# A change to a kernel

A Trainium2 kernel in raw Bass. Each change is traced through the code before it is run; then its result is given, and at the end why.

## The inputs

From the reference program:

~~~python
kernel_name = 'mk_perceiver_d1_seqx_r2_f409d2'
~~~

The reference program's inputs, by name, type and shape:

~~~text
x: float32 [32, 32, 1024]
ctx_2048: float32 [32, 257, 1024]
mask_BxS2_bk0: bool [32, 257]
L0_attn_Wq: float32 [1024, 1024]
L0_attn_Wk: float32 [1024, 1024]
L0_attn_Wv: float32 [1024, 1024]
L0_attn_Wo: float32 [1024, 1024]
L0_ffn_w_gate: float32 [4096, 1024]
L0_ffn_w_up: float32 [4096, 1024]
L0_ffn_w_down: float32 [1024, 4096]
~~~

## The kernel

This version passes the check below. Parts that the changes do not touch are left out, as marked.

~~~python
from contextlib import ExitStack
import concourse.bass as bass
from concourse import mybir
ALU = mybir.AluOpType
ACT = mybir.ActivationFunctionType
AX = mybir.AxisListType
F32 = mybir.dt.float32
F32R = mybir.dt.float32r
U8 = mybir.dt.uint8
P = 128
B, S, D, M = 32, 32, 1024, 257
MB = M // P * P
MT = MB // P
NT = B * S // P
BT = P // S
KD = D // P
HALF = 512
UNIT = 2048
H, DK = 16, 64
HG = 4
NG = H // HG
FT = HG * DK // P
# ... lines 23 to 30 left out
RING = 3
KP = KD // 2
SC, PT, RO = 4, 5, 6
# ... lines 34 to 41 left out
def build(nc, x_in, ctx_in, w_in, block_in, mask_in, ext_in, ext_t_in, out):
    stack = ExitStack()
    with stack:
        offsets = {}
        def sb(where, name, shape, dt=F32):
            offsets[name] = nc.sbuf_base
            return where.enter_context(nc.sbuf_tensor(name, shape, dt))
        def sb_at(name, over, at, shape, dt=F32):
            return nc.alloc_sbuf_tensor_at(name, shape, dt, offset=offsets[over] + at)
        def sem(name):
            return stack.enter_context(nc.semaphore(name))
        x = sb(stack, "x", [P, NT, D])
        xn = [sb(stack, f"xn{i}", [P, D]) for i in range(2)]
        ident = sb(stack, "ident", [P, P])
        causal = sb(stack, "causal", [P, S])
# ... lines 57 to 69 left out
        ctx0 = sb(a, "ctx0", [P, BT, 2, MT, HALF])
        ctx2 = sb(a, "ctx2", [P, BT, 2, MT, HALF])
        cT = [sb(a, f"cT{i}", [P, BT, 2, MB]) for i in range(RING)]
        ctx1 = sb(a, "ctx1", [P, BT, 2, MT, HALF])
        ctx = [ctx0, ctx1, ctx2]
        xt = sb(a, "xt", [P, KD, P])
# ... lines 76 to 78 left out
        extT = sb(a, "extT", [P, KD, B])
# ... lines 80 to 89 left out
        xT_hi = [None, sb(stack, "xT_hi1", [P, KD, HALF], F32R)]
        xT_lo = [None, sb(stack, "xT_lo1", [P, KD, HALF], F32R)]
        xT_hi[0] = sb(stack, "xT_hi0", [P, KD, HALF], F32R)
        xT_lo[0] = sb(stack, "xT_lo0", [P, KD, HALF], F32R)
        raw.append(sb(stack, "raw1", [P, UNIT]))
        w_hi.append(sb(stack, "w_hi1", [P, UNIT], F32R))
        w_lo.append(sb(stack, "w_lo1", [P, UNIT], F32R))
        raw += [sb(stack, f"raw{i}", [P, UNIT]) for i in (2, 3)]
        s = ExitStack()
        qT = sb(s, "qT", [P, FT, NT * P])
        kT = sb(s, "kT", [P, FT, NT * P])
        v = sb(s, "v", [P, NT, HG * DK])
        att = [sb(s, f"att{i}", [P, 2, 2, S]) for i in range(2)]
        att_p = [sb(s, f"att_p{i}", [P, HG, S]) for i in range(2)]
        att_z = [sb(s, f"att_z{i}", [P, HG, P]) for i in range(2)]
# ... lines 105 to 113 stand in the diff
        h_hi = sb(stack, "h_hi", [P, 2, NT * P], F32R)
        h_lo = sb(stack, "h_lo", [P, 2, NT * P], F32R)
        spare = sb(stack, "spare", [P, 3, BLK])
        K4 = 4 * HALF
        t3_hi = sb_at("t3_hi", "raw0", 0, [P, K4], F32R)
        t3_lo = sb_at("t3_lo", "raw1", 0, [P, K4], F32R)
        t2_raw = sb_at("t2_raw", "w_lo0", 0, [P, K4])
        t4_raw = sb_at("t4_raw", "w_lo1", 0, [P, K4])
        t1_top = sb_at("t1_top", "xT_hi1", 0, [P, K4])
        t1_raw = sb_at("t1_raw", "xT_lo1", 0, [P, K4])
        KB = 1024
        block_at = [("raw3", 0), ("raw3", 4 * KB), ("raw2", 0), ("raw2", 4 * KB), ("w_hi2", 0), ("w_hi2", 4 * KB),
                    ("h_hi", 0)]
        b_hi = [sb_at(f"b_hi{i}", o, at, [P, BLK], F32R) for i, (o, at) in enumerate(block_at)]
        b_lo = [sb_at(f"b_lo{i}", o, at + 2 * KB, [P, BLK], F32R) for i, (o, at) in enumerate(block_at)]
        raw_at = [("spare", 0), ("spare", 2 * KB), ("spare", 4 * KB), ("xn0", 2 * KB), ("w_lo2", 0), ("w_lo2", 2 * KB)]
        blk = [sb_at(f"blk{i}", o, at, [P, BLK]) for i, (o, at) in enumerate(raw_at)]
# ... lines 131 to 136 left out
        ps = stack.enter_context(nc.psum_tensor("ps", [P, 8, HALF], F32))
# ... lines 138 to 173 left out
        xn_ready = sem("xn_ready")
        xn_odd_ready = sem("xn_odd_ready")
        xt_psum = sem("xt_psum")
        xt_hi_done = sem("xt_hi_done")
        xt_ready = sem("xt_ready")
        q_done = sem("q_done")
        k_done = sem("k_done")
        v_done = sem("v_done")
        q_kept = sem("q_kept")
        k_kept = sem("k_kept")
        v_kept = sem("v_kept")
        att_done = sem("att_done")
        att_read = sem("att_read")
        att_top_ready = sem("att_top_ready")
        att_exp = sem("att_exp")
# ... lines 189 to 196 stand in the diff
        wo_free = sem("wo_free")
        gu_done = sem("gu_done")
        silu_done = sem("silu_done")
        h_done = sem("h_done")
        h_hi_done = sem("h_hi_done")
        h_ready = sem("h_ready")
        down_done = sem("down_done")
        down_added = sem("down_added")
        t_raw = sem("t_raw")
        t_hi_done = sem("t_hi_done")
        t_own = sem("t_own")
        t_ready = sem("t_ready")
        blk_full = [sem(f"blk_full{i}") for i in range(RAW_SLOTS)]
        sum_done = sem("sum_done")
# ... lines 211 to 223 left out
        def sg(half):
            return xn[0][:, half * HALF:(half + 1) * HALF]
        def gf(half):
            return xn[1][:, half * HALF:(half + 1) * HALF]
        block = stack.enter_context(nc.Block())
        def by_act(c):
            return 3 if c % KP < 2 else 2
        def act_before(c):
            return c // KP * 10 + (0, 3, 6, 8)[c % KP]
        def dve_before(c):
            return c * BT - act_before(c)
        ROW_BANKS = (6, 6, 0, 2, 6, 0, 2, 2)
        def by_act_row(t):
            return t == 0 or t % 2 == 1
        def row_count(t):
            return sum(by_act_row(i) == by_act_row(t) for i in range(t + 1))
        TURN_BANKS = (2, 2, 2, 2, 2, 2, 2, 6)
# ... lines 241 to 247 stand in the diff
        Y = 4
        X = 0
        DOWN_BANKS = (X, Y, X, Y, X, Y, X)
        DOWN_STARTS = (True, True, False, True, False, False, False)
        ADD_TO = ((0, 0), (0, 0), (0, 1), (1, 1), (1, 1), (0, 1), (1, 0))
        ADDED_TWICE = {1: 0, 4: 3, 5: 2}
        def part_of_x(place, q):
            half, col = ADD_TO[place]
            return x[:, half * 4 + 2 * q:half * 4 + 2 * q + 2, col * HALF:(col + 1) * HALF]
        def added(c, place, q):
            return c * ADDS + (FIRST_ADDS - ADDS + 2 * place + q + 1)
        def w_slot(n):
            return (n if n < 14 else 14 + 2 * (n - 14)) % BLOCK_SLOTS
        def h_slot(k):
# ... lines 262 to 266 left out
        def hidden(tensor, part):
            i, j = part
            return tensor[:, i, j * HALF:(j + 1) * HALF]
# ... lines 270 to 272 left out
        def _(sync):
# ... lines 274 to 297 left out
            def blocks(c, first, last):
                for j in range(first, last):
# ... lines 300 to 315 left out
            sync.wait_ge(wo_done, NG * NT)
# ... lines 317 to 336 left out
            for place in (1, 4, 5, 6):
                half, col = ADD_TO[place]
                cols = slice(col * HALF, (col + 1) * HALF)
                for i in range(4):
                    t = half * 4 + i
# ... lines 342 to 345 left out
        def _(pool):
            pool.memset(ident[:, :], 0.0).then_inc(const_done, 1)
# ... lines 348 to 350 left out
            pool.affine_select(out=ident[:, :], in_=ident[:, :], compare_op=ALU.not_equal, fill=1.0,
                               base=0, pattern=[[-1, P]], channel_multiplier=1).then_inc(const_done, 1)
            for b in range(BT):
                q = slice(b * S, (b + 1) * S)
                pool.wait_ge(const_done, 4 + b)
                pool.affine_select(out=causal[q, :], in_=causal[q, :], compare_op=ALU.is_ge,
                                   fill=CAUSAL_FILL, base=0, pattern=[[-1, S]],
# ... lines 358 to 362 left out
            def scales(n, t):
# ... lines 364 to 368 left out
                pool.tensor_tensor(shift[:, t, :], mean_var[:, t, 0:1], rstd[:, t, :], ALU.mult)\
                    .then_inc(mean_scaled, 1)
                pool.wait_ge(mean_scaled, count)
                pool.tensor_scalar(shift[:, t, :], shift[:, t, :], -1.0, 1.0, ALU.mult, ALU.mult)\
                    .then_inc(scale_ready, 1)
            def weights(slot, pair, wslot):
                pool.wait_ge(hi_done, pair + 1)
                pool.tensor_tensor(w_lo[wslot][:, :], raw[slot][:, :], w_hi[wslot][:, :].bitcast(F32),
                                   ALU.subtract).then_inc(split_done[slot], 1)
# ... lines 378 to 387 left out
            pool.wait_ge(wo_free, 1)
            for i in range(2):
                pool.memset(att_z[i][:, :, :], 0.0).then_inc(z_zero, 1)
# ... lines 391 to 401 left out
            def block_split(c, n, src):
                pool.wait_ge(block_hi, (c - 1) * WB + (n + 1))
                slot = w_slot(n)
                pool.tensor_tensor(b_lo[slot][:, :], src[:, :], b_hi[slot][:, :].bitcast(F32),
                                   ALU.subtract).then_inc(block_lo, 1)
            def hidden_split(c, k, src):
                pool.wait_ge(hid_hi, (c - 1) * HB + (k + 1))
                pool.tensor_tensor(b_lo[h_slot(k)][:, :], src, b_hi[h_slot(k)][:, :].bitcast(F32),
                                   ALU.subtract).then_inc(hid_lo_late, 1)
# ... lines 411 to 414 left out
            def unit(c, u):
# ... lines 416 to 420 left out
                combine(s_sum, a21, a22, ALU.add)
# ... lines 422 to 424 left out
                combine(s_sum, s_sum, a11, ALU.subtract)
                combine(a21, a11, a21, ALU.subtract)
# ... lines 427 to 429 left out
                combine(s_sum, a12, s_sum, ALU.subtract)
# ... lines 431 to 433 left out
            def down_unit(c):
# ... lines 435 to 439 left out
                combine(s_sum, b12, b11, ALU.subtract)
                block_split(c, 15, b21)
                pool.wait_ge(sum_done, (c - 1) * 12 + 9)
                combine(t_sum, b22, s_sum, ALU.subtract)
                combine(b12, b22, b12, ALU.subtract)
                block_split(c, 16, t_sum)
                split_before(c, 17)
                combine(t_sum, b21, t_sum, ALU.subtract)
# ... lines 448 to 459 left out
            def hidden_sum(dst, one, other):
                pool.tensor_tensor(dst, one, other, ALU.subtract).then_inc(hid_diff, 1)
            A11, A12, A21, A22 = [hidden(hid, part) for part in ((0, 0), (1, 0), (0, 1), (1, 1))]
# ... lines 463 to 469 left out
        def _(act):
# ... lines 471 to 474 left out
            def next_turned(t):
                act.wait_ge(next_psum, t + 1)
                act.activation(flat(xt[:, 0:4, :]), ps[:, RO, :], ACT.Copy).then_inc(next_act_done, 1)
            def context(t, j):
                c = t * KP + j
                for b in range(by_act(c)):
                    act.wait_ge(c_psum, c * BT + b + 1)
                    act.activation(flat(cT[c % RING][:, b, :, :]), ps[:, b, :], ACT.Copy)\
                        .then_inc(c_act_done, 1)
            def exps(t):
                act.wait_ge(top_ready, t + 1)
                act.activation(prob[:, MC:].rearrange("p (e b) -> p e b", b=B),
                               sc_sb[:, MB:MC].unsqueeze(1).broadcast_to([P, 2, B]), ACT.Exp,
# ... lines 488 to 490 left out
            def probabilities(t):
                act.wait_ge(pt_psum, t + 1)
                act.activation(flat(pT[:, :, :]), ps[:, PT, 0:MB], ACT.Copy)
                act.activation(p_ext[:, :], ps[0:3 * B, PT, MB:MB + P], ACT.Copy).then_inc(pt_hi_done, 1)
# ... lines 495 to 502 left out
            def row_hi(t):
                act.wait_ge(xt_psum, t + 1)
                act.activation(token_tile(xT_hi, t), tile_psum(ps, ROW_BANKS[t]), ACT.Copy)\
                    .then_inc(xt_hi_done, 1)
            def weights(slot, use, wslot):
                act.wait_ge(raw_full[slot], (use + 1) * 16)
                act.activation(w_hi[wslot][:, :], raw[slot][:, :], ACT.Copy).then_inc(hi_done, 1)
# ... lines 510 to 515 left out
            act.activation(ext[:, :], xn[1][0:3 * B, :], ACT.Copy).then_inc(ext_hi_done, 1)
# ... lines 517 to 553 left out
            def turned_hi(n, t):
                act.wait_ge(xt_psum, NT + t + 1)
                act.activation(token_tile(xT_hi, t), tile_psum(ps, TURN_BANKS[t]), ACT.Copy)\
                    .then_inc(xt_hi_done, 1)
            def keep_queries(g, j):
                act.wait_ge(q_done, g * 4 + (j + 1))
                act.activation(qT[:, j % 2, (j // 2) * HALF:(j // 2 + 1) * HALF],
                               ps[:, Q_BANKS[j], :], ACT.Copy, scale=DK ** -0.5).then_inc(q_kept, 1)
            def group(g, last=False):
                def exps(st):
                    act.wait_ge(att_top_ready, g * 8 + (st + 1))
                    rowsof = flat3(att[st % 2])
                    for h in range(HG):
                        ins = act.activation(att_p[st % 2][:, h, :], rowsof[:, h * S:(h + 1) * S], ACT.Exp,
                                             bias=att_neg[st % 2][:, h:h + 1],
                                             accum_out=att_sum[st % 2][:, h:h + 1])
                    ins.then_inc(att_exp, 1)
                def keep_values(t):
                    act.wait_ge(v_done, g * 8 + (t + 1))
                    act.activation(v[:, t, :], ps[:, 5, 0:HG * DK], ACT.Copy).then_inc(v_kept, 1)
                keep_queries(g, 2)
                keep_queries(g, 3)
                pair_split(g, 2)
                act.wait_ge(k_done, g * 4 + 4)
# ... lines 578 to 593 stand in the diff
                        pair_split(g, 4)
                if not last:
                    keep_queries(g + 1, 0)
                    act.wait_ge(wo_done, (g + 1) * NT)
                    pair_split(g, 5)
                    keep_queries(g + 1, 1)
            keep_queries(0, 0)
            keep_queries(0, 1)
            with act.Fori(0, NG - 1) as g:
                group(g)
            group(NG - 1, last=True)
            act.wait_ge(wo_done, NG * NT)
            pair_split(NG - 1, 5)
            turned_hi(2, NT - 2)
            normalise(2, NT - 1)
            turned_hi(2, NT - 1)
            def first_hidden(n):
                k, half = n // 2, n % 2
                act.wait_ge(gu_done, 3 if n == 1 else n + 1)
                act.activation(sg(half), ps[:, 2 * n, :], ACT.Silu).then_inc(silu_done, 1)
                act.wait_ge(h_done, n + 1)
                act.activation(h_hi[:, k, half * HALF:(half + 1) * HALF], gf(half), ACT.Copy)\
                    .then_inc(h_hi_done, 1)
            def turned_sum_hi(n, dst, src):
                act.wait_ge(t_raw, n)
                act.activation(dst, src, ACT.Copy).then_inc(t_hi_done, 1)
            def block_high(c, n):
# ... lines 621 to 629 left out
                act.activation(b_hi[w_slot(n)][:, :], src[:, :], ACT.Copy).then_inc(block_hi, 1)
# ... lines 631 to 634 left out
            def hidden_high(c, k):
# ... lines 636 to 643 left out
                act.activation(b_hi[h_slot(k)][:, :], src, ACT.Copy).then_inc(hid_hi, 1)
            def keep(c, u, i):
# ... lines 646 to 648 left out
                act.activation(kept[i][:, :], ps[:, Y, :], ACT.Copy).then_inc(part_kept, 1)
# ... lines 650 to 653 left out
            def chunk(c, last=False):
# ... lines 655 to 696 left out
                if not last:
# ... lines 698 to 712 left out
            turned_sum_hi(3, flat(xT_hi[1][:, 0:4, :]), t1_raw[:, :])
# ... lines 714 to 722 left out
            chunk(NC - 1, last=True)
        @block.tensor
        def _(pe):
            def three(dst, stat, moving, start, stop):
                pe.matmul(dst, stat[0], moving[0], start=start, stop=False)
                pe.matmul(dst, stat[0], moving[1], start=False, stop=False)
                return pe.matmul(dst, stat[1], moving[0], start=False, stop=stop)
            def turn(src, banks):
                for k in range(KD):
                    mm = pe.transpose(ps[:, banks + k // 4, (k % 4) * P:(k % 4 + 1) * P],
                                      src[:, k * P:(k + 1) * P], ident[:, :])
                return mm
# ... lines 735 to 741 left out
            def context(t, j):
# ... lines 743 to 745 left out
                for b in range(BT):
# ... lines 747 to 751 left out
                    for e in range(2):
                        at = (2 * j + e) % 4 * P
                        for m in range(MT):
                            mm = pe.transpose(ps[:, b, e * MB + m * P:e * MB + (m + 1) * P],
                                              ctx[t % RING][:, b, j // 2, m, at:at + P], ident[:, :])
                    mm.then_inc(c_psum, 1)
            def extra(t):
# ... lines 759 to 762 left out
                for k in range(KD):
                    pe.matmul(ps[:, PT, EXT:EXT + B], xt[:, k, :], extT[:, k, :], start=(k == 0),
                              stop=(k == KD - 1))
            def scores_of(t, j):
# ... lines 767 to 771 left out
                for e in range(2):
                    k = 2 * j + e
                    for b in range(BT):
                        q = slice(b * S, (b + 1) * S)
                        mm = pe.matmul(ps[q, SC, 0:MB], xt[:, k, q], cT[c % RING][:, b, e, :],
                                       start=(k == 0), stop=(k == KD - 1))
                if j == KP - 1:
                    mm.then_inc(scores_done, 1)
            def probabilities(t):
                pe.wait_ge(exp_done, t + 1)
                for m in range(MT):
                    pe.transpose(ps[:, PT, m * P:(m + 1) * P], prob[:, m * P:(m + 1) * P], ident[:, :])
                pe.transpose(ps[0:3 * B, PT, MB:MB + P], prob[:, MB:], ident[:, :]).then_inc(pt_psum, 1)
            def readout(t):
# ... lines 786 to 793 left out
                for h in range(2):
                    for m in range(MT):
                        for b in range(BT):
                            q = slice(b * S, (b + 1) * S)
                            pe.matmul(ps[q, RO + h, :], pT[:, m, q], ctx[t % RING][:, b, h, m, :],
                                      start=(m == 0), stop=False, skip_group_check=True)
                    mm = pe.matmul(ps[:, RO + h, :], p_ext[:, :], ext[:, h * HALF:(h + 1) * HALF],
                                   start=False, stop=True, skip_group_check=True)
                mm.then_inc(readout_done, 1)
# ... lines 803 to 859 left out
            def stationary(slot, unit, k):
                at = (unit * KD + k) * P
                return w_hi[slot][:, at:at + P], w_lo[slot][:, at:at + P]
            def tokens(k, at, n):
                half, at = at // HALF, at % HALF
                return xT_hi[half][:, k, at:at + n], xT_lo[half][:, k, at:at + n]
            def scores(g, st):
                for h in range(HG):
                    r = slice((h % 2) * DK, (h % 2 + 1) * DK)
                    mm = pe.matmul(ps[:, h % 2, (h // 2) * P:(h // 2 + 1) * P],
                                   qT[r, h // 2, st * P:(st + 1) * P],
                                   kT[r, h // 2, st * P:(st + 1) * P], start=True, stop=True)
                mm.then_inc(att_done, 1)
            def job(bank, pair, j, slices=range(KD), at=0, n=HALF):
                for k in slices:
                    mm = three(ps[:, bank, at:at + n], stationary(pair % 2, j % 2, k),
                               tokens(k, (j // 2) * HALF + at, n), start=(k == 0), stop=(k == KD - 1))
                return mm
            def group(g, last=False):
                for j in (2, 3):
                    job(Q_BANKS[j], 0, j).then_inc(q_done, 1)
                pe.wait_ge(split_done[1], g + 1)
                for j in range(2 * FT):
                    if j == 2:
                        pe.wait_ge(wo_free, g * 8 + 1)
                    job(K_BANKS[j], 1, j).then_inc(k_done, 1)
                pe.wait_ge(split_done[2], g + 1)
                def values(t):
                    W = HG * DK
                    if t == 0:
                        pe.wait_ge(q_kept, g * 4 + 4)
                    else:
                        pe.wait_ge(v_kept, g * 8 + t)
                    for k in range(KD):
                        mm = three(ps[:, 5, 0:W], tokens(k, t * P, P),
# ... lines 895 to 906 stand in the diff
                        pe.wait_ge(v_kept, g * 8 + (t + 1))
# ... lines 908 to 916 stand in the diff
                        pe.wait_ge(split_done[3], g + 1)
                    pe.wait_ge(oT_ready, g * 8 + (t + 1))
                    pe.wait_ge(wo_free, g * 8 + (t + 1))
# ... lines 920 to 926 stand in the diff
                values(0)
                pe.wait_ge(k_kept, g * 4 + 4)
                scores(g, 0)
                values(1)
                pe.wait_ge(att_read, g * 8 + 1)
                scores(g, 1)
# ... lines 933 to 951 stand in the diff
                pe.wait_ge(att_read, (g + 1) * 8)
# ... lines 953 to 974 stand in the diff
            job(Q_BANKS[0], 0, 0).then_inc(q_done, 1)
            turn_rows(7)
            job(Q_BANKS[1], 0, 1).then_inc(q_done, 1)
            pe.wait_ge(xt_ready, NT)
            with pe.Fori(0, NG - 1) as g:
                group(g)
            group(NG - 1, last=True)
            job(1, 0, 1, range(3, KD)).then_inc(gu_done, 1)
            def gate_up(c, k, half, first=False):
                n = 2 * k + half
                if not first:
                    pe.wait_ge(down_added, (c - 1) * 16 + (8 + 2 * n + 2))
                for u in range(2):
                    mm = job(2 * n + u, k, 2 * half + u)
                mm.then_inc(gu_done, 1)
            def down(c):
                pe.wait_ge(split_done[2], c + (ATT_USES + 1))
                for i in range(2 * NT):
                    t, half = i // 2, i % 2
# ... lines 994 to 1001 left out
                    for k in range(2):
                        at = k * D + half * HALF
                        mm = three(ps[:, i % 8, :],
                                   (h_hi[:, k, t * P:(t + 1) * P], h_lo[:, k, t * P:(t + 1) * P]),
                                   (w_hi[2][:, at:at + HALF], w_lo[2][:, at:at + HALF]),
                                   start=(k == 0), stop=(k == 1))
                    mm.then_inc(down_done, 1)
            pe.wait_ge(split_done[1], ATT_USES + 1)
            job(4, 1, 0)
            pe.wait_ge(wo_free, NG * NT + 1)
            norm_tile(2, NT - 1)
            job(5, 1, 1).then_inc(gu_done, 1)
# ... lines 1014 to 1021 left out
            def token_side(place, s):
                hi, lo, first = TOKENS[place]
                if first is None:
                    return hi[:, s * HALF:(s + 1) * HALF], lo[:, s * HALF:(s + 1) * HALF]
                return hi[:, first + s, :], lo[:, first + s, :]
            def unit(c, u):
                for place in range(7):
# ... lines 1029 to 1050 left out
                    for s in range(4):
# ... lines 1052 to 1054 left out
                        for m, (a, b) in enumerate(((0, 0), (0, 1), (1, 0))):
                            mm = pe.matmul(ps[:, bank, :], stat[a], moving[b], start=first and m == 0,
                                           stop=(s == 3 and m == 2), skip_group_check=True)
                    mm.then_inc(product_done, 1)
            def down_unit(c):
                for place in range(7):
# ... lines 1061 to 1068 left out
                    for i in range(4):
                        if i % 2 == 0 and place != 1:
                            pe.wait_ge(down_added, added(c, place - 2, i // 2) if place else added(c - 1, 6, i // 2))
                        stat = [part[:, i * P:(i + 1) * P] for part in (b_hi[h], b_lo[h])]
                        moving = b_hi[w][:, :], b_lo[w][:, :]
                        for m, (a, b) in enumerate(((0, 0), (0, 1), (1, 0))):
                            mm = pe.matmul(ps[:, DOWN_BANKS[place] + i, :], stat[a], moving[b],
                                           start=DOWN_STARTS[place] and m == 0, stop=m == 2,
                                           skip_group_check=True)
                        if i % 2:
                            mm.then_inc(pair_done, 1)
# ... lines 1080 to 1084 left out
        def _(dve):
            marks = [0]
            def noted(ins):
                marks[0] += 1
                ins.then_inc(dve_first, 1)
            def noted_wait():
                dve.wait_ge(dve_first, marks[0])
            def both_stats(dst, t):
                for half in range(2):
                    ins = dve.bn_stats(dst[:, half, :], x[:, t, half * HALF:(half + 1) * HALF])
                return ins
            def next_stats(t):
# ... lines 1097 to 1101 left out
                dve.tensor_scalar(var_next[:, :], mean_var_next[:, 1:2], EPS, None, ALU.add)\
                    .then_inc(next_var_ready, 1)
            def next_normalise(t):
# ... lines 1105 to 1107 left out
                dve.tensor_scalar(xn[0][:, :], x[:, t, :], mean_var_next[:, 0:1], rstd_next[:, :],
                                  ALU.subtract, ALU.mult).then_inc(next_ready, 1)
            def next_turned(t):
                dve.wait_ge(next_psum, t + 1)
                dve.tensor_copy(flat(xt[:, 4:8, :]), ps[:, RO + 1, :]).then_inc(next_dve_done, 1)
            def context(t, j):
                c = t * KP + j
                for b in range(by_act(c), BT):
                    dve.wait_ge(c_psum, c * BT + b + 1)
                    dve.tensor_copy(flat(cT[c % RING][:, b, :, :]), ps[:, b, :]).then_inc(c_dve_done, 1)
            def fills(t):
                noted(dve.tensor_scalar(fill[:, :], mask[:, t, :], BIG, -BIG, ALU.mult, ALU.add))
            def softmax(t):
                dve.wait_ge(scores_done, t + 1)
                noted_wait()
                dve.scalar_tensor_tensor(out=sc_sb[:, 0:MB], in0=ps[:, SC, 0:MB], scalar=D ** -0.5,
                                         in1=mask[:, t, 0:MB], op0=ALU.mult, op1=ALU.mult)
                dve.scalar_tensor_tensor(out=sc_sb[:, MB:MC], in0=ps[:, PT, EXT:EXT + B],
                                         scalar=D ** -0.5, in1=mask[:, t, MB:MC], op0=ALU.mult,
                                         op1=ALU.mult).then_inc(scores_read, 1)
                dve.wait_ge(scores_read, t + 1)
                noted(dve.tensor_tensor(sc_sb[:, :], sc_sb[:, :], fill[:, :], ALU.add))
# ... lines 1130 to 1132 left out
            def sums(t):
                dve.wait_ge(exp_done, t + 1)
                noted(dve.reciprocal(inv[:, :], total[:, :]))
                noted_wait()
                noted(dve.tensor_scalar(inv_valid[:, :], inv[:, :], valid[:, t, :], None, ALU.mult))
            def probabilities(t):
                dve.wait_ge(pt_hi_done, t + 1)
                low = slice(B, 2 * B)
                dve.tensor_tensor(p_ext[low, :], ps[low, PT, MB:MB + P], p_ext[low, :].bitcast(F32),
                                  ALU.subtract).then_inc(pt_ready, 1)
            def add_readout(t):
                dve.wait_ge(readout_done, t + 1)
                noted_wait()
                for half in range(2):
                    part = x[:, t, half * HALF:(half + 1) * HALF]
                    ins = dve.scalar_tensor_tensor(out=part, in0=ps[:, RO + half, :],
                                                   scalar=inv_valid[:, 0:1], in1=part, op0=ALU.mult,
                                                   op1=ALU.add)
                ins.then_inc(readout_free, 1)
            def row_stats(t):
# ... lines 1153 to 1157 left out
                dve.tensor_scalar(mean_var[:, t, 1:2], mean_var[:, t, 1:2], EPS, None, ALU.add)\
                    .then_inc(var_ready, 1)
            def row_normalise(t):
# ... lines 1161 to 1165 left out
                dve.tensor_scalar(xn[0][:, :], x[:, t, :], mean_var[:, t, 0:1], rstd[:, t, :],
                                  ALU.subtract, ALU.mult).then_inc(xn_ready, 1)
            def row_lo(t):
                dve.wait_ge(xt_hi_done, t + 1)
                dve.tensor_tensor(token_tile(xT_lo, t), tile_psum(ps, ROW_BANKS[t]),
                                  token_tile(xT_hi, t).bitcast(F32), ALU.subtract).then_inc(xt_ready, 1)
# ... lines 1172 to 1179 left out
            low = slice(2 * B, 3 * B)
            dve.tensor_tensor(ext[low, :], xn[1][low, :], ext[low, :].bitcast(F32), ALU.subtract)\
# ... lines 1182 to 1221 left out
            class at:
                base = 0
            def mark(ins):
                own[0] += 1
                ins.then_inc(dve_own, 1)
            def settle():
                dve.wait_ge(dve_own, at.base + own[0])
            def tile_stats(t):
                mark(both_stats(stats, t))
                settle()
                mark(dve.bn_aggr(mean_var[:, t, :], stats[:, :, :]))
                settle()
                dve.tensor_scalar(mean_var[:, t, 1:2], mean_var[:, t, 1:2], EPS, None, ALU.add)\
                    .then_inc(var_ready, 1)
            def normalise(n, t):
                dve.wait_ge(scale_ready, NT + t + 1)
                dve.tensor_scalar(xn[0][:, :], x[:, t, :], mean_var[:, t, 0:1], rstd[:, t, :],
                                  ALU.subtract, ALU.mult).then_inc(xn_ready, 1)
            def turned_lo(n, t):
                dve.wait_ge(xt_hi_done, NT + t + 1)
# ... lines 1242 to 1259 stand in the diff
                            q = slice(b * S, (b + 1) * S)
                            src = ps[q, 0:2, 0:2 * P].rearrange("p e (h k) -> p e h k", h=2)
                            ins = dve.tensor_tensor(
                                att[two][q, :, :, :], src[:, :, :, b * S:(b + 1) * S],
                                causal[q, :].unsqueeze(1).unsqueeze(1).broadcast_to([S, 2, 2, S]), ALU.add)
                        ins.then_inc(att_read, 1)
                        dve.wait_ge(att_read, g * 8 + (st + 1))
                        dve.tensor_reduce(att_neg[two][:, :],
                                          flat3(att[two]).rearrange("p (h k) -> p h k", h=HG), AX.X,
# ... lines 1269 to 1306 stand in the diff
            base = at.base
            with dve.Fori(0, NG - 1) as g:
                at.base = g * GROUP_MARKS + base
                group(g)
                assert own[0] - start == GROUP_MARKS, own[0] - start
            at.base = base + GROUP_MARKS * (NG - 2)
            group(NG - 1, True)
            turned_lo(2, NT - 2)
            turned_lo(2, NT - 1)
            def first_hidden(n):
                k, half = n // 2, n % 2
                cols = slice(half * HALF, (half + 1) * HALF)
                dve.wait_ge(silu_done, n + 1)
                dve.tensor_tensor(gf(half), sg(half), ps[:, 2 * n + 1, :], ALU.mult).then_inc(h_done, 1)
                dve.wait_ge(h_hi_done, n + 1)
                dve.tensor_tensor(h_lo[:, k, cols], gf(half), h_hi[:, k, cols].bitcast(F32),
                                  ALU.subtract).then_inc(h_ready, 1)
            def first_add(first, last):
                for i in range(first, last):
                    t, half = i // 2, i % 2
                    part = x[:, t, half * HALF:(half + 1) * HALF]
                    dve.wait_ge(down_done, i + 1)
                    dve.tensor_tensor(part, ps[:, i % 8, :], part, ALU.add).then_inc(down_added, 1)
            inputs = (slice(0, 4), slice(4, 8))
            def b_side(half, j):
                return (flat(xT_hi[half][:, inputs[j], :]).bitcast(F32),
                        flat(xT_lo[half][:, inputs[j], :]).bitcast(F32))
# ... lines 1334 to 1336 left out
            def combine(dst, one, other, op, raw=False):
                ins = dve.tensor_tensor(dst, one, other, op)
                if raw:
                    ins.then_inc(t_raw, 1)
                else:
                    ins.then_inc(t_own, 1)
# ... lines 1343 to 1345 left out
            def turned_sum_lo(n, dst, src, high):
                dve.wait_ge(t_hi_done, n)
                dve.tensor_tensor(dst, src, high.bitcast(F32), ALU.subtract).then_inc(t_ready, 1)
            first_hidden(0)
            dve.wait_ge(split_done[0], ATT_USES + 1)
            combine(raw[0][:, :], b22[0], b12[0], ALU.subtract)
            combine(raw[1][:, :], b22[1], b12[1], ALU.subtract)
            combined()
            combine(raw[1][:, :], raw[1][:, :], raw[0][:, :], ALU.add, raw=True)
# ... lines 1355 to 1357 left out
            combine(t2_raw[:, :], raw[1][:, :], b11[0], ALU.add)
            combined()
            combine(t2_raw[:, :], t2_raw[:, :], b11[1], ALU.add, raw=True)
# ... lines 1361 to 1363 left out
            combine(t1_top[:, :], b12[0], b11[0], ALU.subtract)
            first_add(0, 2)
            combine(t1_raw[:, :], b12[1], b11[1], ALU.subtract)
            first_add(2, 4)
            combined()
            combine(t1_raw[:, :], t1_raw[:, :], t1_top[:, :], ALU.add, raw=True)
            first_add(4, 7)
            turned_sum_lo(3, flat(xT_lo[1][:, 0:4, :]), t1_raw[:, :], flat(xT_hi[1][:, 0:4, :]))
            first_add(7, 10)
            combine(t4_raw[:, :], b21[0], t2_raw[:, :], ALU.subtract)
            first_add(10, 13)
            combined()
            combine(t4_raw[:, :], t4_raw[:, :], b21[1], ALU.add, raw=True)
# ... lines 1377 to 1380 left out
            def gather(c, u, i):
# ... lines 1382 to 1386 left out
                if u == 0:
                    dve.tensor_tensor(hidden(hid, PARTS[i]), ps[:, Y + bank, :], kept[k][:, :], ALU.add)\
                        .then_inc(c_done, 1)
                else:
                    dve.tensor_tensor(ps[:, Y + to, :], ps[:, Y + bank, :], kept[k][:, :], ALU.add)\
# ... lines 1392 to 1395 left out
                    dve.tensor_tensor(here, ps[:, Y + to, :], here, ALU.mult).then_inc(c_done, 1)
            def combine_hidden(dst, one, other, op):
                dve.tensor_tensor(dst, one, other, op).then_inc(hid_summed, 1)
            def low(c, k):
                src = (A11, A12, h_sum[1][:, :], h_sum[0][:, :])[k]
                dve.wait_ge(hid_hi, (c - 1) * HB + (k + 1))
                dve.tensor_tensor(b_lo[h_slot(k)][:, :], src, b_hi[h_slot(k)][:, :].bitcast(F32),
                                  ALU.subtract).then_inc(hid_lo, 1)
            def add(c, place, q):
# ... lines 1405 to 1409 left out
                part = part_of_x(place, q)
                dve.tensor_tensor(part, ps[:, bank:bank + 2, :], part, ALU.add).then_inc(down_added, 1)
            A11, A12, A21, A22 = [hidden(hid, part) for part in ((0, 0), (1, 0), (0, 1), (1, 1))]
            with dve.Fori(1, NC) as c:
# ... lines 1414 to 1417 left out
                low(c, 0)
                gather(c, 1, 2)
                low(c, 1)
                gather(c, 1, 3)
                dve.wait_ge(c_done, c * 8)
                combine_hidden(h_sum[0][:, :], A21, A22, ALU.add)
                dve.wait_ge(hid_summed, (c - 1) * 2 + 1)
                combine_hidden(h_sum[1][:, :], h_sum[0][:, :], A11, ALU.subtract)
                add(c, 0, 0)
                low(c, 2)
                add(c, 0, 1)
                low(c, 3)
                add(c, 1, 0)
                add(c, 1, 1)
# ... lines 1432 to 1438 stand in the diff
    return ap if n == 2 else ap.rearrange(f"p {' '.join(names)} -> p ({' '.join(names)})")
def flat3(t):
    return t[:, :, :, :].rearrange("p a b c -> p (a b c)")
def tile_psum(ps, bank):
    return ps[:, bank:bank + 2, :].rearrange("p e (k n) -> p (e k) n", n=P)
def kernel(x, ctx_2048, mask_BxS2_bk0, L0_attn_Wq, L0_attn_Wk, L0_attn_Wv, L0_attn_Wo,
           L0_ffn_w_gate, L0_ffn_w_up, L0_ffn_w_down):
    import numpy as np
    import concourse.bacc as bacc
    from concourse.bass_utils import run_bass_kernel_spmd
    ctx, msk = np.asarray(ctx_2048), np.asarray(mask_BxS2_bk0)
    halves = ctx[:, :MB].reshape(NT, BT, MT, P, 2, HALF).transpose(0, 4, 1, 3, 2, 5)\
        .reshape(NT * 2 * BT, P, MT, HALF)
    def tiles_of(w, first, n):
        part = np.asarray(w)[first * P:(first + n) * P]
        return part.reshape(n, P, KD, P).transpose(3, 0, 2, 1).reshape(P, -1)
    def moving(w, first, n):
        part = np.asarray(w)[first * P:(first + n) * P]
        return part.reshape(n * P, KD, P).transpose(2, 1, 0).reshape(P, -1)
    def by_input(w, first, n):
        part = np.asarray(w)[:, first * P:(first + n) * P]
        return part.reshape(D, n, P).transpose(2, 1, 0).reshape(P, -1)
    pairs = []
    for g in range(NG):
        pairs += [tiles_of(L0_attn_Wq, g * FT, FT), tiles_of(L0_attn_Wk, g * FT, FT),
                  moving(L0_attn_Wv, g * FT, FT), by_input(L0_attn_Wo, g * FT, FT)]
# ... lines 1465 to 1467 left out
    def a_blocks(w, c):
        part = np.asarray(w)[2 * c * P:(2 * c + 2) * P].reshape(2, P, 2, 4, P).transpose(0, 2, 4, 3, 1)
        return [part[i, j].reshape(P, BLK) for i, j in ((0, 0), (1, 0), (1, 1), (0, 1))]
    def d_blocks(w, c):
        part = np.asarray(w)[:, 2 * c * P:(2 * c + 2) * P].reshape(2, HALF, 2, P).transpose(2, 0, 3, 1)
        return [part[i, j] for i, j in ((0, 0), (0, 1), (1, 1), (1, 0))]
# ... lines 1474 to 1476 left out
    by_token = np.zeros((B, S, MC), msk.dtype)
# ... lines 1478 to 1480 left out
    arrays = {
# ... lines 1482 to 1487 left out
        "ext_t": np.ascontiguousarray(ctx[:, MB].T.reshape(KD, P, B).transpose(1, 0, 2)),
# ... lines 1489 to 1492 left out
    out = nc.dram_tensor("out", (B * S, D), F32, kind="ExternalOutput").ap()
    build(nc, *args, out)
    r = run_bass_kernel_spmd(nc, [{f"in_{n}": arr for n, arr in arrays.items()}], core_ids=[0])
    return r.results[0]["out"].reshape(B, S, D)
~~~

## The check

Each version is built for the chip and then run in the instruction-level simulator with its race detector on. The run must end, and the outputs must be finite and agree with the reference within bounds. A version can fail by a data race, a semaphore race, a deadlock, NaN or inf, wrong values, a read of memory that it has not written, or a refusal by the build. The simulator fills memory that was never written with NaN and refuses most reads of bytes that still belong to an earlier tile.

## Change 1, to the kernel above

~~~diff
--- before.py
+++ after.py
@@ -105,9 +105,8 @@
         att_neg = [sb(s, f"att_neg{i}", [P, HG]) for i in range(2)]
         att_sum = [sb(s, f"att_sum{i}", [P, HG]) for i in range(2)]
         att_inv = [sb(s, f"att_inv{i}", [P, HG]) for i in range(2)]
-        o_sb = sb(s, "o_sb", [P, HG * DK])
-        oT_hi = sb(s, "oT_hi", [P, FT, P], F32R)
-        oT_lo = sb(s, "oT_lo", [P, FT, P], F32R)
+        oT_hi = [sb(s, f"oT_hi{i}", [P, FT, P], F32R) for i in range(2)]
+        oT_lo = [sb(s, f"oT_lo{i}", [P, FT, P], F32R) for i in range(2)]
         s.close()
         w_hi.append(sb(stack, "w_hi2", [P, UNIT], F32R))
         w_lo.append(sb(stack, "w_lo2", [P, UNIT], F32R))
@@ -189,8 +188,6 @@
         att_turned = sem("att_turned")
         z_zero = sem("z_zero")
         pv_done = sem("pv_done")
-        o_ready = sem("o_ready")
-        oT_psum = sem("oT_psum")
         oT_hi_done = sem("oT_hi_done")
         oT_ready = sem("oT_ready")
         wo_done = sem("wo_done")
@@ -241,7 +238,7 @@
         TURN_AFTER = (None, 0, 1, 2, 3, 4, 5, None)
         Q_BANKS = (0, 1, 4, 5)
         K_BANKS = (2, 3, 6, 7)
-        TURNED_HEADS = slice(HG * DK, HG * DK + FT * P)
+        HEADS = slice(0, FT * P)
         UNIT_BANKS = (0, 2, 0, 1, 0, 3, 2)
         UNIT_STARTS = (True, True, False, True, False, True, False)
         PARTS = ((0, 0), (1, 1), (1, 0), (0, 1))
@@ -578,16 +575,16 @@
                 pair_split(g, 3)
                 keep_values(0)
                 for st in range(NT + 2):
-                    if st >= 2:
-                        act.wait_ge(oT_psum, g * 8 + (st - 1))
-                        act.activation(flat(oT_hi[:, :, :]), ps[:, 4, TURNED_HEADS], ACT.Copy)\
-                            .then_inc(oT_hi_done, 1)
                     if last and st >= 4:
                         turned_hi(2, st - 4)
                     if st < NT:
                         exps(st)
                     if st + 1 < NT:
                         keep_values(st + 1)
+                    if 1 <= st <= NT:
+                        act.wait_ge(pv_done, g * 8 + st)
+                        act.activation(flat(oT_hi[(st - 1) % 2][:, :, :]), ps[:, 4, HEADS], ACT.Copy)\
+                            .then_inc(oT_hi_done, 1)
                     if last and st % 2 == 0 and st >= 4:
                         normalise(2, st - 3)
                     if st + 1 == NT - 1:
@@ -895,12 +892,6 @@
                                    (w_hi[0][:, k * W:(k + 1) * W], w_lo[0][:, k * W:(k + 1) * W]),
                                    start=(k == 0), stop=(k == KD - 1))
                     mm.then_inc(v_done, 1)
-                def turn_heads(t):
-                    pe.wait_ge(o_ready, g * 8 + (t + 1))
-                    for f in range(FT):
-                        mm = pe.transpose(ps[:, 4, (FT + f) * P:(FT + f + 1) * P],
-                                          o_sb[:, f * P:(f + 1) * P], ident[:, :])
-                    mm.then_inc(oT_psum, 1)
                 def attend(t):
                     pe.wait_ge(att_turned, g * 8 + (t + 1))
                     if t == NT - 1:
@@ -908,9 +899,9 @@
                     if t >= 1:
                         pe.wait_ge(oT_ready, g * 8 + t)
                     for h in range(HG):
-                        mm = pe.matmul(ps[:, 4, h * DK:(h + 1) * DK],
-                                       att_z[t % 2][:, (h % 2) * 2 + h // 2, :],
-                                       v[:, t, h * DK:(h + 1) * DK], start=True, stop=True)
+                        r = slice((h % 2) * DK, (h % 2 + 1) * DK)
+                        mm = pe.matmul(ps[r, 4, (h // 2) * P:(h // 2 + 1) * P], v[:, t, h * DK:(h + 1) * DK],
+                                       att_z[t % 2][:, (h % 2) * 2 + h // 2, :], start=True, stop=True)
                     mm.then_inc(pv_done, 1)
                 def project(t):
                     if t == 0:
@@ -920,7 +911,7 @@
                     for f in range(FT):
                         for half in range(2):
                             at = f * D + half * HALF
-                            mm = three(ps[:, 6 + half, :], (oT_hi[:, f, :], oT_lo[:, f, :]),
+                            mm = three(ps[:, 6 + half, :], (oT_hi[t % 2][:, f, :], oT_lo[t % 2][:, f, :]),
                                        (w_hi[1][:, at:at + HALF], w_lo[1][:, at:at + HALF]),
                                        start=(f == 0), stop=(f == FT - 1))
                     mm.then_inc(wo_done, 1)
@@ -933,19 +924,12 @@
                 values(2)
                 attend(0)
                 for st in range(2, NT):
-                    if st > 2:
-                        turn_heads(st - 2)
                     pe.wait_ge(att_read, g * 8 + st)
                     scores(g, st)
-                    if st == 2:
-                        turn_heads(0)
                     if st < NT - 1:
                         values(st + 1)
-                        attend(st - 1)
-                        project(st - 2)
-                    else:
-                        project(st - 2)
-                        attend(st - 1)
+                    attend(st - 1)
+                    project(st - 2)
                     if last and st >= 3:
                         norm_tile(2, st - 3)
                 pe.wait_ge(split_done[0], g + 2)
@@ -953,22 +937,19 @@
                 if last:
                     pe.wait_ge(xt_ready, NT + 4)
                 job(0, 0, 0, range(0, 4))
-                turn_heads(NT - 2)
-                mm = job(0, 0, 0, range(4, KD))
-                if not last:
-                    mm.then_inc(q_done, 1)
                 attend(NT - 1)
                 project(NT - 2)
+                mm = job(0, 0, 0, range(4, KD))
                 if last:
                     norm_tile(2, NT - 3)
-                turn_heads(NT - 1)
-                if last:
                     job(1, 0, 1, range(0, 3))
                 else:
-                    job(1, 0, 1).then_inc(q_done, 1)
+                    mm.then_inc(q_done, 1)
                 project(NT - 1)
                 if last:
                     norm_tile(2, NT - 2)
+                else:
+                    job(1, 0, 1).then_inc(q_done, 1)
             pe.wait_ge(split_done[0], 1)
             turn_rows(6)
             pe.wait_ge(xt_ready, 6)
@@ -1242,18 +1223,19 @@
                 dve.tensor_tensor(token_tile(xT_lo, t), tile_psum(ps, TURN_BANKS[t]),
                                   token_tile(xT_hi, t).bitcast(F32), ALU.subtract).then_inc(xt_ready, 1)
             dve.memset(att_inv[0][:, :], 0.0).then_inc(wo_free, 1)
+            def add_projected(g, t):
+                dve.wait_ge(wo_done, g * 8 + (t + 1))
+                for half in range(2):
+                    part = x[:, t, half * HALF:(half + 1) * HALF]
+                    ins = dve.tensor_tensor(part, ps[:, 6 + half, :], part, ALU.add)
+                ins.then_inc(wo_free, 1)
             def group(g, last=False):
                 for j in range(2 * FT):
                     dve.wait_ge(k_done, g * 4 + (j + 1))
                     dve.tensor_copy(kT[:, j % 2, (j // 2) * HALF:(j // 2 + 1) * HALF], ps[:, K_BANKS[j], :])\
                         .then_inc(k_kept, 1)
-                for st in range(NT + 2):
+                for st in range(NT + (2 if last else 3)):
                     two = st % 2
-                    if st >= 2:
-                        dve.wait_ge(oT_hi_done, g * 8 + (st - 1))
-                        dve.tensor_tensor(flat(oT_lo[:, :, :]), ps[:, 4, TURNED_HEADS],
-                                          flat(oT_hi[:, :, :]).bitcast(F32), ALU.subtract)\
-                            .then_inc(oT_ready, 1)
                     if st < NT:
                         dve.wait_ge(att_done, g * 8 + (st + 1))
                         for b in range(BT):
@@ -1269,38 +1251,37 @@
                                           ALU.max, negate=True).then_inc(att_top_ready, 1)
                     if last and st >= 4:
                         turned_lo(2, st - 4)
+                    if not last and st >= 3:
+                        add_projected(g, st - 3)
                     if st < NT:
                         dve.wait_ge(att_exp, g * 8 + (st + 1))
+                        mark(dve.reciprocal(att_inv[two][:, :], att_sum[two][:, :]))
+                        settle()
+                        mark(dve.tensor_tensor(att_p[two][:, :, :], att_p[two][:, :, :],
+                                               att_inv[two][:, :].unsqueeze(2).broadcast_to([P, HG, S]),
+                                               ALU.mult))
+                        settle()
                         for b in range(BT):
                             q = slice(b * S, (b + 1) * S)
                             ins = dve.transpose(att_z[two][q, :, b * S:(b + 1) * S], att_p[two][q, :, :])
                         ins.then_inc(att_turned, 1)
-                        mark(dve.reciprocal(att_inv[two][:, :], att_sum[two][:, :]))
-                        settle()
                     if last and st % 2 and st >= 3:
                         if st > 3:
                             dve.wait_ge(xt_psum, NT + st - 4)
                         normalise(2, st - 3)
                     if 1 <= st <= NT:
-                        dve.wait_ge(pv_done, g * 8 + st)
-                        by = att_inv[(st - 1) % 2][:, :].rearrange("p (e h) -> p h e", e=2)
-                        dve.tensor_tensor(o_sb[:, :].rearrange("p (h e d) -> p h e d", h=2, e=2),
-                                          ps[:, 4, 0:HG * DK].rearrange("p (h e d) -> p h e d", h=2, e=2),
-                                          by.unsqueeze(3).broadcast_to([P, 2, 2, DK]), ALU.mult)\
-                            .then_inc(o_ready, 1)
-                    if st >= 2:
-                        dve.wait_ge(wo_done, g * 8 + (st - 1))
-                        for half in range(2):
-                            part = x[:, st - 2, half * HALF:(half + 1) * HALF]
-                            ins = dve.tensor_tensor(part, ps[:, 6 + half, :], part, ALU.add)
-                        ins.then_inc(wo_free, 1)
-                        if last and st == NT + 1:
+                        dve.wait_ge(oT_hi_done, g * 8 + st)
+                        dve.tensor_tensor(flat(oT_lo[(st - 1) % 2][:, :, :]), ps[:, 4, HEADS],
+                                          flat(oT_hi[(st - 1) % 2][:, :, :]).bitcast(F32), ALU.subtract)\
+                            .then_inc(oT_ready, 1)
+                    if last and st >= 2:
+                        add_projected(g, st - 2)
+                        if st == NT + 1:
                             dve.wait_ge(hi_done, ATT_PAIRS + 2)
                             dve.tensor_tensor(w_lo[1][:, :], raw[1][:, :], w_hi[1][:, :].bitcast(F32),
                                               ALU.subtract).then_inc(split_done[1], 1)
-                        if last:
-                            dve.wait_ge(wo_free, g * 8 + st)
-                            tile_stats(st - 2)
+                        dve.wait_ge(wo_free, g * 8 + st)
+                        tile_stats(st - 2)
             dve.wait_ge(z_zero, 2)
             dve.wait_ge(const_done, 4 + BT)
             start = own[0]
@@ -1432,7 +1413,7 @@
                 for place in range(2, 7):
                     for q in range(2):
                         add(c, place, q)
-GROUP_MARKS = 8
+GROUP_MARKS = 16
 def flat(ap):
     n = len(ap.shape)
     names = "abcd"[:n - 1]
~~~

### Trace

1. The hunks in order.
 - Allocation: `o_sb` goes; `oT_hi`, `oT_lo` become pairs of [P, 2, 128] F32R (1 KiB each).
 - Semaphores `o_ready`, `oT_psum` go.
 - `HEADS` (columns 0:256 of bank 4) replaces `TURNED_HEADS`.
 - ACT: the `oT_hi` copy moves to `1 <= st <= NT` and waits `pv_done`.
 - PE: `turn_heads` goes; `attend` swaps operands and writes `ps[r, 4, ...]`; `project` indexes `t % 2`; loop order changes.
 - PE tail: the `job` pieces move around `attend(7)`, `project(6)`, `project(7)`.
 - DVE: `add_projected` split out, one step later when not last; probabilities are scaled before the transpose; `oT_lo` moves.
 - `GROUP_MARKS` goes from 8 to 16.

2. Space. Scope `s` held 3 KiB here and now holds 4 KiB. It is qT 8, kT 8, v 8, att 1, att_p 1, att_z 4 KiB, six 16-byte arrays, then 4 KiB: about 34.1 KiB. The later w_hi2, w_lo2, h_hi, h_lo and spare over the same start take 8+8+8+8+6 = 38 KiB, with 2 KiB per spare block as `raw_at` shows. So the peak does not grow.

3. Does the longer tail hit later tenants? `oT_hi1` and the lo pair lie over the end of h_lo and over spare 0, with less than 200 bytes into spare 1. The spare blocks are DMA targets; `sync.wait_ge(wo_done, NG * NT)` is printed, but the exact calls before it are partly left out. The old `oT_lo` already lay over spare 0; for those bytes of spare 1 no printed line shows an early load.

4. Operands of the new matmul. lhsT is `v[:, t, h*64:(h+1)*64]` (K=128, M=64), rhs `att_z[t % 2][:, e, :]` (K=128, N=128), out 64 partitions × 128 columns. Output starts are partitions 0 and 64, legal column positions by the Trainium skill's tensor engine page, which takes the column tile from the output's start partition. All four use K=128, so no different row tiles share the bank.

5. Values. The result is sum over keys of v[k,d]·att_z[k,q], the transpose of the old product. Head h lands in column block h//2 at partition (h%2)*64+d, so feature h*64+d sits at block f=h//2, matching `by_input`. att_z index `(h % 2) * 2 + h // 2` is the e, h order of `att`. Each matmul has start and stop: head 2 clears bits over head 0's quadrants, but the Trainium skill's PSUM page says bits clear, not data, and nothing accumulates there. Values hold.

6. Normalisation. `att_p` [P,4,32] times `att_inv` broadcast on axis 2 uses the same head index as `att_sum[:, h]`. DVE waits `att_exp`; reciprocal, `settle`, multiply, `settle`, transpose. Same-engine reads after writes each have a wait. Marks per non-last group: 2 × 8 = 16, equal to the assert. For the last group three loop trips give 48, and one traced body of 16 plus `GROUP_MARKS * (NG - 2)` = 32 agrees.

7. Can ACT overwrite `att_p[st % 2]` while DVE still transposes tile st-2? ACT at st-1 waited `pv_done` ≥ g*8+st-1, from attend(st-2), which waited `att_turned` for that tile. Ordered.

8. DVE no longer waits `pv_done`: is att_z protected? At step st DVE writes the buffer read by attend(st-2). At st-1 it waited `oT_hi_done` ≥ g*8+st-1, which ACT raises after `pv_done` for tile st-2. For st=0 of the next group the buffer's last reader was tile 6, and tile 7 for st=1; both were covered at st=7 and 8.

9. The oT pair. ACT writes slot T%2 after `pv_done` T+1. The last PE reader is project(T-2), issued before attend(T): for T=2, project(0) in trip 2 and attend(2) in trip 3; T=7 follows project(5). The tensor engine page states that matmuls complete in program order, so the increment covers it. DVE's lo write follows through `oT_hi_done`; its old hi read is covered by `oT_ready` in attend.

10. Bank 4. attend(t≥1) waits `oT_ready` ≥ g*8+t, after the DVE read, which itself follows ACT's. project(7) waits `oT_ready` 8 before the next group's `job(4...)`; attend(0) there comes after values(0) waited `q_kept` g*4+4. No two engines overlap.

11. Deadlock, ordinary group. Trip st on PE: scores(st), values(st+1), attend(st-1), project(st-2). st=2: attend(1) needs `att_turned` 2 and `oT_ready` 1 from DVE st=1; project(0) needs `wo_free` 1, the memset. st=3: project(1) needs `wo_free` 2, from DVE's add(0) at st=3, which needs only scores(3) and project(0), both earlier on PE. ACT st: exps, keep_values(st+1), then `pv_done` st; values(st+1) precedes attend(st-1) on PE, so no cycle. Tail: attend(7) needs DVE st=7; project(6) needs add(5) at st=8, and oT_lo(7) there needs only attend(7). project(7) needs add(6) at st=9; add(7) is st=10, inside range(11).

12. Between groups: job(0) finishes before project(7) with `q_done`, ACT keeps queries, then waits `wo_done`; PE runs project(7) and then job(1). Bank 0's open accumulation is interrupted only by writes to 4, 6 and 7. Bank 6 as K bank waits `wo_free` g*8+1, which add(7) meets before DVE enters the next group.

13. Last group. DVE adds tile st-2 at st and then `wait_ge(wo_free, g*8+st)`: 1+24+(st-1) adds gives 24+st, exact. turned_lo(st-4) needs norm_tile(st-4) in PE trip st-1, whose normalise ran at st-1 on DVE (odd) or ACT (even). At st=8, turned_lo(4) needs norm_tile(4) of trip 7; project(6) needs add(5) at st=7. norm_tile(5) needs ACT's normalise(5) at st=8, after `pv_done` 8, and attend(7) already ran. project(7) then gets `oT_ready` 8 and `wo_free` 8 from DVE st=8; norm_tile(6) follows normalise(6) at st=9. No cycle.

14. Weighing. Every traced count and order closes. The riskiest access is the write of `oT_hi[(st - 1) % 2]` over project's operand, closed by `act.wait_ge(pv_done, g * 8 + st)` with PE order; a small doubt remains on unseen DMA starts over the scope's tail. The forecast is that the version passes.

Verdict before the run: it passes the check (chance of passing: 88 in 100).

### Result

The version passed the check. It also gave the right result on a Trainium2 chip.

## Why change 1 passed

A near version failed with a data race:

~~~text
PsumBankConflict: PSUM bank conflict (core 0): PE WRITE(ps) and the earlier DVE READ(ps) both use PSUM bank 4, partitions 0-31, and nothing orders them: the earlier instruction is DVE instruction #249 and engine PE is only synchronized with DVE instructions through #248.
Prior Instruction I-5561 : DVE TensorTensor wait:S[oT_hi_done]>=R[DVE_tmp_5514] out=[dt.float32r@oT_lo0_set:[[256, 128], [1, 256]]] in=[dt.float32@ps_set+2048:[[4096, 128], [1, 256]], dt.float32@oT_hi0_set:[[256, 128], [1, 256]]] op=AluOpType.subtract  update:S[oT_ready]++1
[cut]
~~~

From that version to this one:

~~~diff
--- before.py
+++ after.py
@@ -239,6 +239,5 @@
         Q_BANKS = (0, 1, 4, 5)
         K_BANKS = (2, 3, 6, 7)
-        def heads(t):
-            return slice(t % 2 * FT * P, (t % 2 + 1) * FT * P)
+        HEADS = slice(0, FT * P)
         UNIT_BANKS = (0, 2, 0, 1, 0, 3, 2)
         UNIT_STARTS = (True, True, False, True, False, True, False)
@@ -585,5 +584,5 @@
                     if 1 <= st <= NT:
                         act.wait_ge(pv_done, g * 8 + st)
-                        act.activation(flat(oT_hi[(st - 1) % 2][:, :, :]), ps[:, 4, heads(st - 1)], ACT.Copy)\
+                        act.activation(flat(oT_hi[(st - 1) % 2][:, :, :]), ps[:, 4, HEADS], ACT.Copy)\
                             .then_inc(oT_hi_done, 1)
                     if last and st % 2 == 0 and st >= 4:
@@ -898,10 +897,9 @@
                     if t == NT - 1:
                         pe.wait_ge(v_kept, g * 8 + (t + 1))
-                    if t >= 2:
-                        pe.wait_ge(oT_ready, g * 8 + (t - 1))
+                    if t >= 1:
+                        pe.wait_ge(oT_ready, g * 8 + t)
                     for h in range(HG):
                         r = slice((h % 2) * DK, (h % 2 + 1) * DK)
-                        at = heads(t).start + (h // 2) * P
-                        mm = pe.matmul(ps[r, 4, at:at + P], v[:, t, h * DK:(h + 1) * DK],
+                        mm = pe.matmul(ps[r, 4, (h // 2) * P:(h // 2 + 1) * P], v[:, t, h * DK:(h + 1) * DK],
                                        att_z[t % 2][:, (h % 2) * 2 + h // 2, :], start=True, stop=True)
                     mm.then_inc(pv_done, 1)
@@ -1274,5 +1272,5 @@
                     if 1 <= st <= NT:
                         dve.wait_ge(oT_hi_done, g * 8 + st)
-                        dve.tensor_tensor(flat(oT_lo[(st - 1) % 2][:, :, :]), ps[:, 4, heads(st - 1)],
+                        dve.tensor_tensor(flat(oT_lo[(st - 1) % 2][:, :, :]), ps[:, 4, HEADS],
                                           flat(oT_hi[(st - 1) % 2][:, :, :]).bitcast(F32), ALU.subtract)\
                             .then_inc(oT_ready, 1)
~~~

The tightest place is bank 4, now one [P, 256] region in which PE writes each tile's transposed heads and from which ACT copies and DVE subtracts. `pe.wait_ge(oT_ready, g * 8 + t)` before `attend(t)`, t >= 1, holds PE until DVE has read tile t-1. DVE's own `dve.wait_ge(oT_hi_done, g * 8 + st)` places ACT's read earlier still, so one wait covers both readers.

The near version put odd and even tiles in different halves of bank 4 and waited only for `g * 8 + (t - 1)`, from t = 2. Separate columns did not help: the message says "both use PSUM bank 4, partitions 0-31", and DVE #249 is a subtract into `oT_lo0` from `ps_set+2048`, so an even tile in the lower half. The PE write is cut off; likely it is `attend` of the next, odd tile in the upper half, since PE was "only synchronized with DVE instructions through #248".

The deciding rule is the Trainium skill's PSUM page: two engines collide by bank and 32-partition quadrant, even at disjoint columns. The message agrees. The first tile of a later group has no `oT_ready` wait in `attend`; `project(7)` waited for count 8 of the previous group before PE went on.

The trace in hindsight. The forecast was right. Step 10 decided it: `attend(t)` waits for DVE's read of the previous tile, and that read follows ACT's. The recounts hold: 34.1 KiB in scope `s` against 38 KiB laid over it, 16 marks per non-last group, and `wo_free` at 24+st in the last group. Step 3 rested on left-out DMA lines; the pass settles that doubt for the simulator, and the right result on the chip shows no harm from it there. Step 14 took `oT_hi[(st - 1) % 2]` as the riskiest write; the near run shows the bank 4 wait was the narrower place.

To carry over. When a change makes PE write a PSUM bank that another engine is still reading, check that PE's wait covers the last read of the whole bank in those partitions; using other columns of the same bank does not allow a wait one tile shorter.
